# Main loop cut to the groups that hold edges, source-index load split in two, and the layer-norm tail rebalanced between the Scalar and Vector engines

A Trainium2 kernel in raw Bass, reviewed for correctness before it was run.

## The reference

~~~python
import numpy as np
import jax
import jax.numpy as jnp
def _softmax(x, axis=-1):
    return jax.nn.softmax(x, axis=axis)
def _gelu(x):
    return jax.nn.gelu(x, approximate=True)
def _silu(x):
    return jax.nn.silu(x)
def _sigmoid(x):
    return jax.nn.sigmoid(x)
def _layernorm(x, axis=-1, eps=1e-05):
    m = jnp.mean(x, axis=axis, keepdims=True)
    v = jnp.var(x, axis=axis, keepdims=True)
    return (x - m) / jnp.sqrt(v + eps)
def _scatter_add(tgt, idx, src, axis=0):
    return tgt.at[idx].add(src)
def _segment_sum(src, seg, n):
    return jax.ops.segment_sum(src, seg, n)
kernel_name = 'mk_gnn_resnorm_d1_gnn_r8_5393a1'
def setup_inputs(seed: int=0):
    np.random.seed(seed)
    _w = jnp.asarray
    def _rec_inputs():
        import jax
        import jax.numpy as jnp
        _gk = jax.random.key(seed)
        x = -0.000202 + 1 * jax.random.normal(jax.random.fold_in(_gk, 1), (6250, 128), jnp.float32)
        _s = jax.random.randint(jax.random.fold_in(_gk, 2), (100000,), 0, 6250, jnp.int32)
        _d = jax.random.randint(jax.random.fold_in(_gk, 3), (100000,), 0, 6250, jnp.int32)
        _loop = jnp.arange(6250, dtype=jnp.int32)
        src = jnp.concatenate([_s, _d, _loop])
        dst = jnp.concatenate([_d, _s, _loop])
        _o = jnp.argsort(dst, stable=True)
        src = src[_o]
        dst = dst[_o]
        edge_attr_32 = 0.000196303 + 1.00016 * jax.random.normal(jax.random.fold_in(_gk, 12), (206250, 32), jnp.float32)
        edge_attr_32_n2 = 0.000196303 + 1.00016 * jax.random.normal(jax.random.fold_in(_gk, 13), (206250, 32), jnp.float32)
        edge_weight = jax.random.uniform(jax.random.fold_in(_gk, 14), (206250,), jnp.float32, 0.0, 0.999999)
        return (x, src, dst, edge_attr_32, edge_attr_32_n2, edge_weight)
    x, src, dst, edge_attr_32, edge_attr_32_n2, edge_weight = _rec_inputs()
    def _L0_gnn_setup():
        import jax, jax.numpy as jnp
        import numpy as np
        N_NODES = 6250
        N_EDGES = 100000
        D = 128
        D_RAD = 32
        D_SPH = 32
        NUM_HEADS = 8
        HEAD_DIM = D // NUM_HEADS
        AVG_NUM_NEIGHBORS = 16.0
        key = jax.random.key(seed)
        ks = jax.random.split(key, 17)
        s = lambda fan_in: 1.0 / np.sqrt(fan_in)
        return {'node_feats': jax.random.normal(ks[0], (N_NODES, D), jnp.float32), 'edge_feats': jax.random.normal(ks[1], (N_EDGES, D_RAD), jnp.float32), 'chi_scalar': jax.random.normal(ks[2], (N_EDGES, D_SPH), jnp.float32), 'cutoffs': jax.random.uniform(ks[3], (N_EDGES,), jnp.float32), 'senders': jax.random.randint(ks[4], (N_EDGES,), 0, N_NODES, jnp.int32), 'receivers': jax.random.randint(ks[5], (N_EDGES,), 0, N_NODES, jnp.int32), 'rad_W1': jax.random.normal(ks[6], (D_RAD, D), jnp.float32) * s(D_RAD), 'rad_b1': jnp.zeros((D,), jnp.float32), 'rad_W2': jax.random.normal(ks[7], (D, D), jnp.float32) * s(D), 'rad_b2': jnp.zeros((D,), jnp.float32), 'sph_W1': jax.random.normal(ks[8], (D_SPH, D), jnp.float32) * s(D_SPH), 'sph_b1': jnp.zeros((D,), jnp.float32), 'sph_W2': jax.random.normal(ks[9], (D, D), jnp.float32) * s(D), 'sph_b2': jnp.zeros((D,), jnp.float32), 'Wq': jax.random.normal(ks[10], (D, D), jnp.float32) * s(D), 'Wk': jax.random.normal(ks[11], (D, D), jnp.float32) * s(D), 'Wv': jax.random.normal(ks[12], (D, D), jnp.float32) * s(D)}
    _L0_gnn_all = _L0_gnn_setup()
    _L0_gnn_in = {k: v for k, v in _L0_gnn_all.items() if k in ('rad_W1', 'rad_b1', 'rad_W2', 'rad_b2', 'sph_W1', 'sph_b1', 'sph_W2', 'sph_b2', 'Wq', 'Wk', 'Wv')}
    del _L0_gnn_all
    return {'x': x, 'src': src, 'dst': dst, 'edge_attr_32': edge_attr_32, 'edge_attr_32_n2': edge_attr_32_n2, 'edge_weight': edge_weight, 'L0_gnn_rad_W1': _L0_gnn_in['rad_W1'], 'L0_gnn_rad_b1': _L0_gnn_in['rad_b1'], 'L0_gnn_rad_W2': _L0_gnn_in['rad_W2'], 'L0_gnn_rad_b2': _L0_gnn_in['rad_b2'], 'L0_gnn_sph_W1': _L0_gnn_in['sph_W1'], 'L0_gnn_sph_b1': _L0_gnn_in['sph_b1'], 'L0_gnn_sph_W2': _L0_gnn_in['sph_W2'], 'L0_gnn_sph_b2': _L0_gnn_in['sph_b2'], 'L0_gnn_Wq': _L0_gnn_in['Wq'], 'L0_gnn_Wk': _L0_gnn_in['Wk'], 'L0_gnn_Wv': _L0_gnn_in['Wv']}
def reference(x, src, dst, edge_attr_32, edge_attr_32_n2, edge_weight, L0_gnn_rad_W1, L0_gnn_rad_b1, L0_gnn_rad_W2, L0_gnn_rad_b2, L0_gnn_sph_W1, L0_gnn_sph_b1, L0_gnn_sph_W2, L0_gnn_sph_b2, L0_gnn_Wq, L0_gnn_Wk, L0_gnn_Wv):
    import jax
    import jax.numpy as jnp
    def _L0_gnn_ref(node_feats, edge_feats, chi_scalar, cutoffs, senders, receivers, rad_W1, rad_b1, rad_W2, rad_b2, sph_W1, sph_b1, sph_W2, sph_b2, Wq, Wk, Wv):
        import jax, jax.numpy as jnp
        import numpy as np
        N_NODES = 6250
        N_EDGES = 100000
        D = 128
        D_RAD = 32
        D_SPH = 32
        NUM_HEADS = 8
        HEAD_DIM = D // NUM_HEADS
        AVG_NUM_NEIGHBORS = 16.0
        n_nodes = node_feats.shape[0]
        w_ij = jax.nn.silu(edge_feats @ rad_W1 + rad_b1) @ rad_W2 + rad_b2
        w_ij = w_ij + (jax.nn.silu(chi_scalar @ sph_W1 + sph_b1) @ sph_W2 + sph_b2)
        w_ij = w_ij.reshape(-1, NUM_HEADS, HEAD_DIM)
        q_i = (node_feats @ Wq).reshape(-1, NUM_HEADS, HEAD_DIM)[receivers]
        k_j = (node_feats @ Wk).reshape(-1, NUM_HEADS, HEAD_DIM)[senders]
        alpha = (q_i * w_ij * k_j).sum(axis=-1) / jnp.sqrt(jnp.float32(HEAD_DIM))
        alpha = alpha * cutoffs[:, None]
        v_j = (node_feats @ Wv)[senders].reshape(-1, NUM_HEADS, HEAD_DIM)
        out = jax.ops.segment_sum(alpha[..., None] * v_j, receivers, num_segments=n_nodes) / AVG_NUM_NEIGHBORS
        return out.reshape(-1, NUM_HEADS * HEAD_DIM)
    x = _layernorm(x + _L0_gnn_ref(x, edge_attr_32, edge_attr_32_n2, edge_weight, src, dst, L0_gnn_rad_W1, L0_gnn_rad_b1, L0_gnn_rad_W2, L0_gnn_rad_b2, L0_gnn_sph_W1, L0_gnn_sph_b1, L0_gnn_sph_W2, L0_gnn_sph_b2, L0_gnn_Wq, L0_gnn_Wk, L0_gnn_Wv), axis=-1)
    return x
_drawn_inputs = setup_inputs
def setup_inputs(seed=0):
    import zlib
    import numpy as np
    out = dict(_drawn_inputs(seed))
    spreads = {'L0_gnn_rad_b1': (0.0, 0.646),
     'L0_gnn_rad_b2': (0.0, 0.392),
     'L0_gnn_sph_b1': (0.0, 0.578),
     'L0_gnn_sph_b2': (0.0, 0.361)}
    factors = {}
    for name, (base, spread) in spreads.items():
        noise = np.random.default_rng([zlib.crc32(name.encode()), seed]).standard_normal(out[name].shape)
        drawn = base * np.exp(spread * noise) if base else spread * noise
        out[name] = jnp.asarray(drawn.astype(out[name].dtype))
    for name, factor in factors.items():
        out[name] = (out[name] * factor).astype(out[name].dtype)
    return out
~~~

## The kernel before

This version passed the check below.

~~~python
import concourse.bass as bass
from concourse import mybir
from contextlib import ExitStack
D = 128
H = 8
HD = 16
R = 32
G = 512
TG = G // 128
W = 32
NPART = 3
WP = W * NPART
def groups(n_edges):
    ng = -(-n_edges // G)
    return ng + (-ng) % 4
def gnn_program(nc, xT, srcT, dstT, dstB, dst0, cutT, ef, w1, b1, w2r, w2s, b2r, b2s, wq, wk, wv, cst, out):
    f32 = mybir.dt.float32
    f32r = mybir.dt.float32r
    bf16 = mybir.dt.bfloat16
    i32 = mybir.dt.int32
    i16 = mybir.dt.int16
    ALU = mybir.AluOpType
    ACT = mybir.ActivationFunctionType
    AX = mybir.AxisListType
    N = xT.shape[1]
    NG = dst0.shape[0]
    T = NG * TG
    NC = -(-N // 128)
    NW = -(-N // W)
    NQ = -(-(max(NW * W, N + W)) // 128) * 128
    NF = N // 128
    TAIL = N - NF * 128
    DR = NG // 4
    assert NQ < 32768 and DR <= 128 and N >= 128
    KS, ES, DS, QS, ZS, HS, MS, OS = 11, 7, 6, 6, 6, 2, 4, 3
    kvtab = nc.dram_tensor("kvtab", [NC * 128, 2 * D], f32, kind="Internal").ap()
    qtab = nc.dram_tensor("qtab", [NQ, NPART * D], bf16, kind="Internal").ap()
    dst16 = nc.dram_tensor("dst16", [NG, G], i16, kind="Internal").ap()
    ctx = ExitStack()
    with ctx:
        def sb(name, shape, dt):
            return ctx.enter_context(nc.sbuf_tensor(name, shape, dt))
        def sem(name):
            return nc.alloc_semaphore(name)
        sp, pool, act, dve, pe = nc.sync, nc.gpsimd, nc.scalar, nc.vector, nc.tensor
        bank = [ctx.enter_context(nc.psum_tensor(f"bank{i}", [128, 512], f32)) for i in range(8)]
        HB = bank[0:3]
        WB = bank[3:5]
        QB = bank[5:7]
        SB = bank[7]
        accT = sb("accT", [128, NQ], f32)
        srcS = sb("srcS", [128, T], i32)
        cutS = sb("cutS", [128, T], f32)
        rel = sb("rel", [128, T], f32)
        base = sb("base", [128, NG], f32)
        basep = sb("basep", [WP, NG], f32)
        basei = sb("basei", [1, NG], i32)
        npass = sb("npass", [1, 1], i32)
        cS = sb("cS", [128, 1 + W + 3 + 128], f32)
        pidx = cS[0:WP, 0:1]
        iota = cS[:, 1:1 + W]
        pmask = cS[0:3, 1 + W:4 + W]
        centre = cS[:, 4 + W:4 + W + 128]
        W1H = sb("W1H", [128, 2, D], f32r)
        W1L = sb("W1L", [128, 2, D], f32r)
        W2r = sb("W2r", [D, D], f32)
        W2s = sb("W2s", [D, D], f32)
        B1 = sb("B1", [D, 2], f32)
        b2p = sb("b2p", [3, 512], bf16)
        ones3 = sb("ones3", [3, 128], bf16)
        ones = sb("ones", [128, 128], f32)
        eps = sb("eps", [128, 1], f32)
        kvt = sb("kvt", [128, KS, TG, 2 * D], f32)
        eft = sb("eft", [128, ES, G], f32)
        zt = sb("zt", [128, ZS, G], f32r)
        dbt = sb("dbt", [WP, DS, G], i16)
        qwt = sb("qwt", [WP, QS, D], bf16)
        ot = sb("ot", [WP, OS, G], bf16)
        oh = sb("oh", [128, MS, TG, W], f32)
        hs = sb("hs", [128, HS, 2, G], f32)
        t1 = sb("t1", [128, 2, TG, D], f32)
        t2 = sb("t2", [128, 2, TG, D], f32)
        al = sb("al", [128, 2, TG, H], f32)
        ac = sb("ac", [128, 2, TG, H], f32)
        msg = sb("msg", [128, MS, TG, D], f32)
        with ExitStack() as pre:
            def psb(name, shape, dt):
                return pre.enter_context(nc.sbuf_tensor(name, shape, dt))
            WA = psb("WA", [D, 3 * D], f32)
            w1f = psb("w1f", [128, 2, D], f32)
            dsti = psb("dsti", [128, T], i32)
            dbi = psb("dbi", [DR, 4 * G], i32)
            db16 = psb("db16", [DR, 4 * G], i16)
            d0i = psb("d0i", [128, NG], i32)
            KN, QN = 8, 6
            qx = psb("qx", [128, QN, 4, NPART, D], bf16)
            def kvs(b, n):
                return kvt[:, b % KN, 0:n, :]
            def qs(b):
                return qx[:, b % QN, :, :, :]
            d0f = psb("d0f", [128, NG], f32)
            mm = psb("mm", [128, 8], f32)
            b2w = psb("b2w", [3, 4 * D], f32)
            b2t = psb("b2t", [3, 3 * D], bf16)
            zq = psb("zq", [128, NPART * D], bf16)
            s_dst, s_tab, s_wkv, s_wq, s_set, s_eps, s_z, s_d, s_bad, s_badp, s_np, s_win = [
                sem(f"s_{n}") for n in ("dst", "tab", "wkv", "wq", "set", "eps", "z", "d", "bad", "badp",
                                        "np", "win")]
            s_kvp, s_kvc, s_qp, s_q1, s_r0, s_q2, s_q3, s_w1, s_db, s_zo, s_do, s_par, s_dbi, s_cut, s_src = [
                sem(f"s_{n}") for n in ("kvp", "kvc", "qp", "q1", "r0", "q2", "q3", "w1", "db", "zo", "do",
                                        "par", "dbi", "cut", "src")]
            s_kvo = [sem(f"s_kvo{i}") for i in range(KN)]
            s_qo = [sem(f"s_qo{i}") for i in range(QN)]
            NK = -(-NC // 2)
            NQB = -(-NC // 4)
            XC = 1024
            cuts = list(range(0, N, XC))
            s_xt = [sem(f"s_xt{i}") for i in range(len(cuts))]
            sp.dma_start(WA[:, 0:D], wk).then_inc(s_wkv, 16)
            sp.dma_start(WA[:, D:2 * D], wv).then_inc(s_wkv, 16)
            for i, c in enumerate(cuts):
                e = min(N, c + XC)
                sp.dma_start(accT[:, c:e], xT[:, c:e]).then_inc(s_xt[i], 16)
            sp.dma_start(WA[:, 2 * D:3 * D], wq).then_inc(s_wq, 16)
            act.dma_start(d0i[:, :], dst0.rearrange("(a n) -> a n", a=1).broadcast_to([128, NG])).then_inc(s_dst, 16)
            n_par = 0
            for o, i in ((cS[:, :], cst), (w1f[:, :, :], w1),
                         (b2w[:, 0:D], b2r.rearrange("(a n) -> a n", a=1).broadcast_to([3, D])),
                         (b2w[:, D:2 * D], b2s.rearrange("(a n) -> a n", a=1).broadcast_to([3, D]))):
                act.dma_start(o, i).then_inc(s_par, 16)
                n_par += 16
            act.dma_start(dsti[:, :], dstT).then_inc(s_dst, 16)
            act.dma_start(srcS[:, :], srcT).then_inc(s_src, 16)
            pool.memset(accT[:, N:NQ], 0.0).then_inc(s_set, 1)
            pool.memset(ones[:, :], 1.0).then_inc(s_set, 1)
            pool.memset(ones3[:, :], 1.0).then_inc(s_set, 1)
            pool.memset(zq[:, :], 0.0).then_inc(s_z, 1)
            pool.memset(eps[:, :], 1e-5).then_inc(s_eps, 1)
            def xload(c):
                return min((c + 1) * 128 - 1, N - 1) // XC
            pe.wait_ge(s_set, 3)
            pe.wait_ge(s_wkv, 32)
            seen = -1
            for c in range(NC):
                if xload(c) > seen:
                    seen = xload(c)
                    pe.wait_ge(s_xt[seen], 16)
                b, j = c // 2, c % 2
                if j == 0 and b >= 3:
                    pe.wait_ge(s_kvc, b - 2)
                m = pe.matmul(HB[b % 3][:, j * 256:(j + 1) * 256], accT[:, c * 128:(c + 1) * 128], WA[:, 0:2 * D],
                              start=True, stop=True)
                if j == 1 or c == NC - 1:
                    m.then_inc(s_kvp, 1)
                if c == NC * 5 // 8:
                    pe.wait_ge(s_bad, 1)
                    pe.matmul(SB[:, 0:1], ones[:, :], mm[:, 4:5], start=True, stop=True).then_inc(s_badp, 1)
            pe.wait_ge(s_wq, 16)
            for c in range(NC):
                b, j = c // 4, c % 4
                if j == 0 and b >= 2:
                    pe.wait_ge(s_r0, b - 1)
                m = pe.matmul(QB[b % 2][:, j * 128:(j + 1) * 128], accT[:, c * 128:(c + 1) * 128],
                              WA[:, 2 * D:3 * D], start=True, stop=True)
                if j == 3 or c == NC - 1:
                    m.then_inc(s_qp, 1)
            for b in range(NK):
                n = min(2, NC - 2 * b)
                act.wait_ge(s_kvp, b + 1)
                if b >= KN:
                    act.wait_ge(s_kvo[b % KN], 16 * (b // KN))
                act.activation(kvs(b, n), HB[b % 3][:, 0:n * 256].rearrange("p (a f) -> p a f", a=n),
                               ACT.Copy).then_inc(s_kvc, 1)
            def qpart(b, i):
                return qs(b)[:, 0:min(4, NC - 4 * b), i, :]
            def qleft(t, b):
                return t[:, b % 2, 0:min(4, NC - 4 * b), :]
            def qfull(b):
                n = min(4, NC - 4 * b)
                return QB[b % 2][:, 0:n * D].rearrange("p (a f) -> p a f", a=n)
            for b in range(NQB + 1):
                if b < NQB:
                    act.wait_ge(s_qp, b + 1)
                    if b >= QN:
                        act.wait_ge(s_qo[b % QN], 16 * (b // QN))
                    act.activation(qpart(b, 0), qfull(b), ACT.Copy).then_inc(s_q1, 1)
                if b >= 1:
                    act.wait_ge(s_r0, b)
                    act.activation(qpart(b - 1, 1), qleft(t1, b - 1), ACT.Copy).then_inc(s_q2, 1)
            dch = [0]
            def link(ins):
                dch[0] += 1
                ins.then_inc(s_d, 1)
                dve.wait_ge(s_d, dch[0])
            def grouped(t):
                return t.rearrange("p (g t) -> p g t", t=TG)
            def spread(t):
                return t[:, :].rearrange("p (g a) -> p g a", a=1).broadcast_to([128, NG, TG])
            dve.wait_ge(s_dst, 32)
            link(dve.tensor_copy(d0f[:, :], d0i[:, :]))
            link(dve.tensor_tensor(grouped(rel[:, :]), grouped(dsti[:, :]), spread(d0f), ALU.subtract))
            link(dve.tensor_reduce(mm[:, 0:1], rel[:, :], AX.X, ALU.min))
            link(dve.tensor_reduce(mm[:, 1:2], rel[:, :], AX.X, ALU.max))
            link(dve.tensor_scalar(mm[:, 2:3], mm[:, 0:1], 0.0, None, ALU.is_lt))
            link(dve.tensor_scalar(mm[:, 3:4], mm[:, 1:2], W - 0.5, None, ALU.is_gt))
            dve.tensor_tensor(mm[:, 4:5], mm[:, 2:3], mm[:, 3:4], ALU.add).then_inc(s_bad, 1)
            dve.wait_ge(s_par, n_par)
            link(dve.tensor_copy(W1H[:, :, :], w1f[:, :, :]))
            dve.tensor_tensor(W1L[:, :, :], w1f[:, :, :], W1H[:, :, :].bitcast(f32), ALU.subtract).then_inc(s_w1, 1)
            bs, br_, bt = b2w[:, 2 * D:3 * D], b2w[:, 3 * D:4 * D], b2t[:, :]
            link(dve.tensor_tensor(bs, b2w[:, 0:D], b2w[:, D:2 * D], ALU.add))
            link(dve.tensor_copy(bt[:, 0:D], bs))
            link(dve.tensor_tensor(br_, bs, bt[:, 0:D], ALU.subtract))
            link(dve.tensor_copy(bt[:, D:2 * D], br_))
            link(dve.tensor_tensor(bs, br_, bt[:, D:2 * D], ALU.subtract))
            link(dve.tensor_copy(bt[:, 2 * D:3 * D], bs))
            for i in range(3):
                link(dve.tensor_scalar(b2w[:, i * D:(i + 1) * D], bt[:, i * D:(i + 1) * D], pmask[:, i:i + 1], None,
                                       ALU.mult))
            link(dve.tensor_tensor(b2w[:, 0:D], b2w[:, 0:D], b2w[:, D:2 * D], ALU.add))
            link(dve.tensor_tensor(b2w[:, 0:D], b2w[:, 0:D], b2w[:, 2 * D:3 * D], ALU.add))
            for i in range(4):
                dve.tensor_copy(b2p[:, i * D:(i + 1) * D], b2w[:, 0:D]).then_inc(s_w1, 1)
            dve.wait_ge(s_badp, 1)
            link(dve.tensor_scalar(mm[:, 5:6], SB[:, 0:1], 0.5, None, ALU.is_lt))
            link(dve.tensor_scalar(mm[:, 6:7], mm[:, 5:6], -(NW - 1.0), float(NW), ALU.mult, ALU.add))
            dve.tensor_copy(npass[:, :], mm[0:1, 6:7]).then_inc(s_np, 1)
            link(dve.tensor_scalar(base[:, :], d0f[:, :], mm[:, 5:6], None, ALU.mult))
            dve.tensor_tensor(grouped(rel[:, :]), grouped(dsti[:, :]), spread(base), ALU.subtract).then_inc(s_win, 1)
            dve.tensor_scalar(basep[:, :], base[0:WP, :], pidx, None, ALU.add).then_inc(s_win, 1)
            dve.tensor_copy(basei[:, :], base[0:1, :]).then_inc(s_win, 1)
            for b in range(NQB + 1):
                if b < NQB:
                    dve.wait_ge(s_q1, b + 1)
                    if b >= 2:
                        dve.wait_ge(s_q3, b - 1)
                    dve.tensor_tensor(qleft(t1, b), qfull(b), qpart(b, 0), ALU.subtract).then_inc(s_r0, 1)
                if b >= 1:
                    dve.wait_ge(s_q2, b)
                    dve.tensor_tensor(qpart(b - 1, 2), qleft(t1, b - 1), qpart(b - 1, 1), ALU.subtract).then_inc(s_q3, 1)
                if b == min(3, NQB):
                    dve.wait_ge(s_dbi, 16)
                    dve.tensor_copy(db16[:, :], dbi[:, :]).then_inc(s_db, 1)
                if b == min(5, NQB):
                    dve.wait_ge(s_cut, 16)
                    dve.tensor_scalar(cutS[:, :], cutS[:, :], 1.0 / 64.0, None, ALU.mult).then_inc(s_win, 1)
            nkv, nqo = [0] * KN, [0] * QN
            for b in range(NK):
                n = min(2, NC - 2 * b)
                sp.wait_ge(s_kvc, b + 1)
                sp.dma_start(kvtab[b * 256:b * 256 + n * 128, :].rearrange("(a p) f -> p a f", p=128),
                             kvs(b, n)).then_inc(s_kvo[b % KN], 16)
                nkv[b % KN] += 16
            sp.dma_start(dbi[:, :], dstB.rearrange("(p a) n -> p (a n)", a=4)).then_inc(s_dbi, 16)
            sp.dma_start(cutS[:, :], cutT).then_inc(s_cut, 16)
            for o, i in ((W2r[:, :], w2r), (W2s[:, :], w2s), (B1[:, :], b1)):
                sp.dma_start(o, i).then_inc(s_tab, 16)
            sp.wait_ge(s_z, 1)
            for r in range(NC * 128, NQ, 128):
                sp.dma_start(qtab[r:r + 128, :], zq[:, :]).then_inc(s_zo, 16)
            for b in range(NQB):
                n = min(4, NC - 4 * b)
                if b == min(3, NQB - 1):
                    sp.wait_ge(s_db, 1)
                    sp.dma_start(dst16.rearrange("(p a) n -> p (a n)", a=4), db16[:, :]).then_inc(s_do, 16)
                sp.wait_ge(s_q3, b + 1)
                sp.dma_start(qtab[b * 512:b * 512 + n * 128, :].rearrange("(a p) f -> p a f", p=128),
                             qs(b)[:, 0:n, :, :].rearrange("p a c f -> p a (c f)")).then_inc(s_qo[b % QN], 16)
                nqo[b % QN] += 16
            dve.wait_ge(s_win, 4)
            dve.wait_ge(s_do, 16)
            for i in range(KN):
                pool.wait_ge(s_kvo[i], nkv[i])
            pool.wait_ge(s_src, 16)
            sp.wait_ge(s_win, 4)
            pe.wait_ge(s_w1, 5)
            dve.wait_ge(s_set, 3)
            for eng in (sp, pool, act, pe, dve):
                eng.wait_ge(s_np, 1)
        passes = nc.values_load(npass[0:1, 0:1], min_val=1, max_val=NW)
        first = sem("m_first")
        m_kv = [sem(f"m_kv{i}") for i in range(KS)]
        m_ef = [sem(f"m_ef{i}") for i in range(ES)]
        m_db = [sem(f"m_db{i}") for i in range(DS)]
        m_qw = [sem(f"m_qw{i}") for i in range(QS)]
        m_x, m_z, m_l1, m_si, m_w, m_q, m_ot, m_oh = [
            sem(f"m_{n}") for n in ("x", "z", "l1", "si", "w", "q", "ot", "oh")]
        m_t1, m_t2, m_rd, m_al, m_msg, m_sc, m_acc, m_up = [
            sem(f"m_{n}") for n in ("t1", "t2", "rd", "al", "msg", "sc", "acc", "up")]
        last = sem("m_last")
        sems = range(first.num, last.num + 1)
        sp_base = [sp.alloc_register(f"sp_base{i}") for i in range(4)]
        dve_base = [dve.alloc_register(f"dve_base{i}") for i in range(4)]
        with nc.Fori(0, passes):
            def window_start(eng, regs, g):
                if g % 4 == 0:
                    eng.load(regs, basei[0:1, g:g + 4])
                return eng.snap(regs[g % 4], min_val=0, max_val=NQ - W)
            def features(p):
                if p >= ES:
                    sp.wait_ge(m_z, 2 * (p - ES + 1))
                sp.dma_start(eft[:, p % ES, :], ef[p, :, :]).then_inc(m_ef[p % ES], 16)
            AHEAD = 4
            for p in range(min(AHEAD, NG // 2)):
                features(p)
            for g in range(NG):
                if g % 2 == 0 and g // 2 + AHEAD < NG // 2:
                    features(g // 2 + AHEAD)
                if g == 0:
                    sp.wait_ge(s_do, 16)
                if g >= DS:
                    sp.wait_ge(m_ot, g - DS + 1)
                sp.dma_start(dbt[:, g % DS, :], dst16[g:g + 1, :].broadcast_to([WP, G])).then_inc(m_db[g % DS], 16)
                if g == 0:
                    for i in range(QN):
                        sp.wait_ge(s_qo[i], nqo[i])
                    sp.wait_ge(s_zo, 16 * len(range(NC * 128, NQ, 128)))
                if g >= QS:
                    sp.wait_ge(m_q, g - QS + 1)
                at = window_start(sp, sp_base, g)
                sp.dma_start(qwt[:, g % QS, :],
                             qtab[bass.ds(at, W), :].rearrange("n (c f) -> (n c) f", c=NPART)
                             ).then_inc(m_qw[g % QS], 16)
            for g in range(NG):
                if g >= KS:
                    pool.wait_ge(m_msg, g - KS + 1)
                for t in range(TG):
                    pool.indirect_dma_start(
                        kvt[:, g % KS, t, :], None, kvtab,
                        bass.IndirectOffsetOnAxis(ap=srcS[:, g * TG + t:g * TG + t + 1], axis=0),
                    ).then_inc(m_kv[g % KS], 16)
            def half(g):
                return 64 * (g % 2), 64 - 64 * (g % 2)
            def head(g):
                a, _ = half(g)
                p = g // 2
                act.wait_ge(m_ef[p % ES], 16 * (p // ES + 1))
                if g >= ZS:
                    act.wait_ge(m_l1, 2 * (g - ZS + 1))
                act.activation(zt[a:a + 64, g % ZS, :], eft[a:a + 64, p % ES, :], ACT.Copy).then_inc(m_x, 1)
            def rest(g):
                a, b = half(g)
                dve.wait_ge(m_x, g + 1)
                dve.tensor_tensor(zt[b:b + 64, g % ZS, :], eft[a:a + 64, g // 2 % ES, :],
                                  zt[a:a + 64, g % ZS, :].bitcast(f32), ALU.subtract).then_inc(m_z, 1)
            def l1(g):
                pe.wait_ge(m_z, g + 1)
                for j in range(2):
                    i = 2 * g + j
                    if j == 1 and g >= 1:
                        pe.wait_ge(m_si, 2 * g)
                    pe.matmul(HB[i % 3][:, :], W1H[:, j, :], zt[:, g % ZS, :], start=True, stop=False)
                    pe.matmul(HB[i % 3][:, :], W1L[:, j, :], zt[:, g % ZS, :], start=False,
                              stop=True).then_inc(m_l1, 1)
            def gq(g):
                if g == 0:
                    pe.wait_ge(s_q3, NQB)
                    pe.wait_ge(s_tab, 48)
                if g >= 2:
                    pe.wait_ge(m_t2, g - 1)
                pe.wait_ge(m_qw[g % QS], 16 * (g // QS + 1))
                pe.wait_ge(m_ot, g + 1)
                for t in range(TG):
                    m = pe.matmul(QB[g % 2][:, t * D:(t + 1) * D], ot[:, g % OS, t * 128:(t + 1) * 128],
                                  qwt[:, g % QS, :], start=True, stop=True)
                m.then_inc(m_q, 1)
            def l2(g):
                if g == NG - 1:
                    pe.wait_ge(m_si, 2 * NG)
                for j, w2 in ((0, W2r), (1, W2s)):
                    for t in range(TG):
                        pe.matmul(WB[g % 2][:, t * D:(t + 1) * D], hs[:, g % HS, j, t * 128:(t + 1) * 128],
                                  w2[:, :], start=(j == 0 and t == 0), stop=False, skip_group_check=True)
                pe.matmul(WB[g % 2][:, :], ones3[:, :], b2p[:, :], start=False, stop=True,
                          skip_group_check=True).then_inc(m_w, 1)
            def scat(g):
                pe.wait_ge(m_msg, g + 1)
                if g >= 1:
                    pe.wait_ge(m_acc, g)
                for t in range(TG):
                    m = pe.matmul(SB[:, 0:W], msg[:, g % MS, t, :], oh[:, g % MS, t, :],
                                  start=(t == 0), stop=(t == TG - 1))
                m.then_inc(m_sc, 1)
            l1(0)
            for g in range(NG + 3):
                if g >= 3:
                    scat(g - 3)
                if g + 1 < NG:
                    l1(g + 1)
                if g < NG:
                    gq(g)
                    l2(g)
            def silu(g):
                if g == 0:
                    act.wait_ge(s_tab, 48)
                if g >= HS:
                    act.wait_ge(m_w, g - HS + 1)
                for j in range(2):
                    i = 2 * g + j
                    act.wait_ge(m_l1, i + 1)
                    act.activation(hs[:, g % HS, j, :], HB[i % 3][:, :], ACT.Silu,
                                   bias=B1[:, j:j + 1]).then_inc(m_si, 1)
            head(0)
            head(1)
            head(2)
            head(3)
            for g in range(NG):
                if g + 4 < NG:
                    head(g + 4)
                silu(g)
            def window_T(g):
                dve.wait_ge(m_db[g % DS], 16 * (g // DS + 1))
                if g >= OS:
                    dve.wait_ge(m_q, g - OS + 1)
                dve.tensor_scalar(ot[:, g % OS, :], dbt[:, g % DS, :], basep[:, g:g + 1], None,
                                  ALU.is_equal).then_inc(m_ot, 1)
            def window(g):
                if g >= MS:
                    dve.wait_ge(m_sc, g - MS + 1)
                dve.tensor_tensor(oh[:, g % MS, :, :],
                                  iota.rearrange("p (a w) -> p a w", a=1).broadcast_to([128, TG, W]),
                                  rel[:, g * TG:(g + 1) * TG].rearrange("p (t a) -> p t a", a=1)
                                  .broadcast_to([128, TG, W]), ALU.is_equal).then_inc(m_oh, 1)
            def accumulate(g):
                at = window_start(dve, dve_base, g)
                dve.wait_ge(m_sc, g + 1)
                if g >= 1:
                    dve.wait_ge(m_acc, g)
                dve.tensor_tensor(accT[:, bass.ds(at, W)], accT[:, bass.ds(at, W)], SB[:, 0:W],
                                  ALU.add).then_inc(m_acc, 1)
            def next_windows():
                dve.wait_ge(m_q, NG)
                dve.wait_ge(m_oh, NG)
                dve.tensor_scalar(base[:, :], base[:, :], float(W), None, ALU.add).then_inc(m_up, 1)
                dve.tensor_scalar(basep[:, :], basep[:, :], float(W), None, ALU.add).then_inc(m_up, 1)
                dve.tensor_scalar(rel[:, :], rel[:, :], -float(W), None, ALU.add).then_inc(m_up, 1)
                dve.wait_ge(m_up, 3)
                dve.tensor_copy(basei[:, :], base[0:1, :]).then_inc(m_up, 1)
            def tiles(t):
                return t.rearrange("p (t f) -> p t f", t=TG)
            rest(0)
            rest(1)
            rest(2)
            window_T(0)
            window_T(1)
            for g in range(NG + 2):
                if g < NG:
                    s = g % 2
                    dve.wait_ge(m_kv[g % KS], 16 * TG * (g // KS + 1))
                    dve.wait_ge(m_w, g + 1)
                    dve.tensor_tensor(t1[:, s, :, :], tiles(WB[s][:, :]), kvt[:, g % KS, :, 0:D],
                                      ALU.mult).then_inc(m_t1, 1)
                    if g + 2 < NG:
                        window_T(g + 2)
                    dve.wait_ge(m_t1, g + 1)
                    dve.wait_ge(m_q, g + 1)
                    dve.tensor_tensor(t2[:, s, :, :], tiles(QB[s][:, :]), t1[:, s, :, :], ALU.mult).then_inc(m_t2, 1)
                    if g + 3 < NG:
                        rest(g + 3)
                    dve.wait_ge(m_t2, g + 1)
                    dve.tensor_reduce(al[:, s, :, :].rearrange("p t h -> p (t h)"),
                                      t2[:, s, :, :].rearrange("p t (h d) -> p (t h) d", h=H),
                                      AX.X, ALU.add).then_inc(m_rd, 1)
                    window(g)
                if g == NG:
                    next_windows()
                if g >= 2:
                    accumulate(g - 2)
                if g < NG:
                    dve.wait_ge(m_rd, g + 1)
                    dve.tensor_tensor(ac[:, s, :, :], al[:, s, :, :],
                                      cutS[:, g * TG:(g + 1) * TG].rearrange("p (t a) -> p t a", a=1)
                                      .broadcast_to([128, TG, H]), ALU.mult).then_inc(m_al, 1)
                    dve.wait_ge(m_al, g + 1)
                    dve.tensor_tensor(msg[:, g % MS, :, :].rearrange("p t (h d) -> p t h d", h=H),
                                      kvt[:, g % KS, :, D:2 * D].rearrange("p t (h d) -> p t h d", h=H),
                                      ac[:, s, :, :].rearrange("p t (h a) -> p t h a", a=1)
                                      .broadcast_to([128, TG, H, HD]), ALU.mult).then_inc(m_msg, 1)
            dve.wait_ge(m_acc, NG)
            dve.wait_ge(m_up, 4)
            for i in range(KS):
                pool.wait_ge(m_kv[i], 16 * TG * len(range(i, NG, KS)))
            pool.dma_reset(range(m_kv[0].num, m_kv[-1].num + 1))
            nc.all_engine_barrier(sems_to_clear=sems)
        with ExitStack() as fin:
            def fsb(name, shape, dt):
                return fin.enter_context(nc.sbuf_tensor(name, shape, dt))
            y = fsb("y", [128, NC, D], f32)
            sq = fsb("sq", [128, 2, 4, D], f32)
            ss = fsb("ss", [128, NC], f32)
            sd = fsb("sd", [128, NC], f32)
            rs = fsb("rs", [128, NC], f32)
            f_t, f_sq, f_ss, f_sd, f_rs, f_yd, f_ya, f_out = [
                sem(f"f_{n}") for n in ("t", "sq", "ss", "sd", "rs", "yd", "ya", "out")]
            NB = -(-NC // 4)
            def chunks(b):
                return slice(4 * b, min(NC, 4 * b + 4))
            def count(b):
                return chunks(b).stop - 4 * b
            def centred(b):
                return bank[b % 8][:, 0:count(b) * D].rearrange("p (a f) -> p a f", a=count(b))
            def on_act(b):
                return b % 4 == 2
            def wait_scaled(eng, b):
                if on_act(b):
                    eng.wait_ge(f_ya, sum(count(i) for i in range(b + 1) if on_act(i)))
                else:
                    eng.wait_ge(f_yd, sum(not on_act(i) for i in range(b + 1)))
            for b in range(NB):
                if b >= 8:
                    wait_scaled(pe, b - 8)
                for j in range(count(b)):
                    c = 4 * b + j
                    m = pe.matmul(bank[b % 8][:, j * D:(j + 1) * D], accT[:, c * 128:(c + 1) * 128], centre,
                                  start=True, stop=True)
                m.then_inc(f_t, 1)
            def square(b):
                act.wait_ge(f_t, b + 1)
                if b >= 2:
                    act.wait_ge(f_ss, b - 1)
                act.activation(sq[:, b % 2, 0:count(b), :], centred(b), ACT.Square).then_inc(f_sq, 1)
            def root(b):
                act.wait_ge(f_ss, b + 1)
                act.activation(sd[:, chunks(b)], ss[:, chunks(b)], ACT.Sqrt, bias=eps[:, :],
                               scale=1.0 / D).then_inc(f_sd, 1)
            def scale_act(b):
                act.wait_ge(f_rs, b + 1)
                for j in range(count(b)):
                    c = 4 * b + j
                    act.activation(y[:, c, :], bank[b % 8][:, j * D:(j + 1) * D], ACT.Identity,
                                   scale=rs[:, c:c + 1]).then_inc(f_ya, 1)
            act.wait_ge(s_eps, 1)
            for b in range(NB + 3):
                if b < NB:
                    square(b)
                if 1 <= b <= NB:
                    root(b - 1)
                if b >= 3 and on_act(b - 3):
                    scale_act(b - 3)
            def sum_squares(b):
                dve.wait_ge(f_sq, b + 1)
                dve.tensor_reduce(ss[:, chunks(b)], sq[:, b % 2, 0:count(b), :], AX.X, ALU.add).then_inc(f_ss, 1)
            def scale(b):
                dve.wait_ge(f_sd, b + 1)
                dve.reciprocal(rs[:, chunks(b)], sd[:, chunks(b)]).then_inc(f_rs, 1)
                if not on_act(b):
                    dve.wait_ge(f_rs, b + 1)
                    dve.tensor_tensor(y[:, chunks(b), :], centred(b),
                                      rs[:, chunks(b)].rearrange("p (c a) -> p c a", a=1)
                                      .broadcast_to([128, count(b), D]), ALU.mult).then_inc(f_yd, 1)
            for b in range(NB + 2):
                if b < NB:
                    sum_squares(b)
                if b >= 2:
                    scale(b - 2)
            no = 0
            for b in range(NB):
                wait_scaled(sp, b)
                e = min(chunks(b).stop, NF)
                if e > 4 * b:
                    sp.dma_start(out[4 * b * 128:e * 128, :].rearrange("(c p) f -> p c f", p=128),
                                 y[:, 4 * b:e, :]).then_inc(f_out, 16)
                    no += 16
                if chunks(b).stop > NF:
                    sp.dma_start(out[NF * 128:N, :], y[0:TAIL, NF, :]).then_inc(f_out, 16)
                    no += 16
            sp.wait_ge(f_out, no)
def kernel(x, src, dst, edge_attr_32, edge_attr_32_n2, edge_weight, L0_gnn_rad_W1, L0_gnn_rad_b1, L0_gnn_rad_W2,
           L0_gnn_rad_b2, L0_gnn_sph_W1, L0_gnn_sph_b1, L0_gnn_sph_W2, L0_gnn_sph_b2, L0_gnn_Wq, L0_gnn_Wk, L0_gnn_Wv):
    import numpy as np
    import concourse.bacc as bacc
    from concourse.bass_utils import run_bass_kernel_spmd
    n_nodes, n_edges = x.shape[0], src.shape[0]
    ng = groups(n_edges)
    pad = ng * G - n_edges
    def arr(a):
        return np.ascontiguousarray(a)
    def edge_cols(a, mode):
        a = np.pad(arr(a), (0, pad), mode=mode)
        return arr(a.reshape(ng * TG, 128).T)
    def feat(a):
        a = np.pad(arr(a), ((0, pad), (0, 0)))
        return a.reshape(ng, G, R).transpose(0, 2, 1)
    cst = np.zeros((128, 1 + W + 3 + 128), np.float32)
    cst[:, 0] = np.arange(128) // NPART
    cst[:, 1:1 + W] = np.arange(W)
    cst[0:3, 1 + W:4 + W] = np.eye(3)
    cst[:, 4 + W:] = np.eye(128) - 1.0 / D
    w1 = np.zeros((4, R, 2, D), np.float32)
    w1[0::2, :, 0, :] = arr(L0_gnn_rad_W1)
    w1[1::2, :, 1, :] = arr(L0_gnn_sph_W1)
    w1 = w1.reshape(128, 2, D)
    dst_pad = np.pad(arr(dst), (0, pad), mode="edge")
    data = {
        "xT": arr(arr(x).T),
        "srcT": edge_cols(src, "constant"),
        "dstT": edge_cols(dst, "edge"),
        "dstB": arr(dst_pad.reshape(ng, G)),
        "dst0": arr(dst_pad[::G]),
        "cutT": edge_cols(edge_weight, "constant"),
        "ef": arr(np.concatenate([feat(edge_attr_32), feat(edge_attr_32_n2)], 1).reshape(ng // 2, 128, G)),
        "w1": w1,
        "b1": arr(np.stack([arr(L0_gnn_rad_b1), arr(L0_gnn_sph_b1)], 1)),
        "w2r": arr(L0_gnn_rad_W2), "w2s": arr(L0_gnn_sph_W2), "b2r": arr(L0_gnn_rad_b2), "b2s": arr(L0_gnn_sph_b2),
        "wq": arr(L0_gnn_Wq), "wk": arr(L0_gnn_Wk), "wv": arr(L0_gnn_Wv), "cst": cst,
    }
    nc = bacc.Bacc("TRN2", target_bir_lowering=False, num_devices=1)
    args = {n: nc.dram_tensor(f"in_{n}", a.shape, mybir.dt.from_np(a.dtype), kind="ExternalInput").ap()
            for n, a in data.items()}
    out = nc.dram_tensor("out_0", (n_nodes, D), mybir.dt.float32, kind="ExternalOutput").ap()
    gnn_program(nc, out=out, **args)
    r = run_bass_kernel_spmd(nc, [{f"in_{n}": a for n, a in data.items()}], core_ids=[0])
    return r.results[0]["out_0"]
~~~

## The change

The main loop should run only over the `NE` groups that hold real edges, not over the count padded to a multiple of four. The source indices load in two pieces, so that the gathers of the first sixteen groups need only a small early transfer and the rest arrives behind the k/v table stores. In the tail, two of every three blocks get their sums of squares from the Scalar engine's accumulator output, the Vector engine does all the scaling, and the result is staged in the gather buffer, which is idle by then. The window-base copy moves to the end of the pass, off the path of the last accumulations.

~~~diff
--- before.py
+++ after.py
@@ -12,9 +12,9 @@
 WP = W * NPART
 def groups(n_edges):
     ng = -(-n_edges // G)
     return ng + (-ng) % 4
-def gnn_program(nc, xT, srcT, dstT, dstB, dst0, cutT, ef, w1, b1, w2r, w2s, b2r, b2s, wq, wk, wv, cst, out):
+def gnn_program(nc, n_edges, xT, srcT, dstT, dstB, dst0, cutT, ef, w1, b1, w2r, w2s, b2r, b2s, wq, wk, wv, cst, out):
     f32 = mybir.dt.float32
     f32r = mybir.dt.float32r
     bf16 = mybir.dt.bfloat16
     i32 = mybir.dt.int32
@@ -30,8 +30,11 @@
     NQ = -(-(max(NW * W, N + W)) // 128) * 128
     NF = N // 128
     TAIL = N - NF * 128
     DR = NG // 4
+    NE = -(-n_edges // G)
+    SE = TG * min(16, NG // 2)
+    NP = -(-NE // 2)
     assert NQ < 32768 and DR <= 128 and N >= 128
     KS, ES, DS, QS, ZS, HS, MS, OS = 11, 7, 6, 6, 6, 2, 4, 3
     kvtab = nc.dram_tensor("kvtab", [NC * 128, 2 * D], f32, kind="Internal").ap()
     qtab = nc.dram_tensor("qtab", [NQ, NPART * D], bf16, kind="Internal").ap()
@@ -105,11 +108,11 @@
             zq = psb("zq", [128, NPART * D], bf16)
             s_dst, s_tab, s_wkv, s_wq, s_set, s_eps, s_z, s_d, s_bad, s_badp, s_np, s_win = [
                 sem(f"s_{n}") for n in ("dst", "tab", "wkv", "wq", "set", "eps", "z", "d", "bad", "badp",
                                         "np", "win")]
-            s_kvp, s_kvc, s_qp, s_q1, s_r0, s_q2, s_q3, s_w1, s_db, s_zo, s_do, s_par, s_dbi, s_cut, s_src = [
+            s_kvp, s_kvc, s_qp, s_q1, s_r0, s_q2, s_q3, s_w1, s_db, s_zo, s_do, s_par, s_dbi, s_cut, s_src, s_src2 = [
                 sem(f"s_{n}") for n in ("kvp", "kvc", "qp", "q1", "r0", "q2", "q3", "w1", "db", "zo", "do",
-                                        "par", "dbi", "cut", "src")]
+                                        "par", "dbi", "cut", "src", "src2")]
             s_kvo = [sem(f"s_kvo{i}") for i in range(KN)]
             s_qo = [sem(f"s_qo{i}") for i in range(QN)]
             NK = -(-NC // 2)
             NQB = -(-NC // 4)
@@ -129,9 +132,9 @@
                          (b2w[:, D:2 * D], b2s.rearrange("(a n) -> a n", a=1).broadcast_to([3, D]))):
                 act.dma_start(o, i).then_inc(s_par, 16)
                 n_par += 16
             act.dma_start(dsti[:, :], dstT).then_inc(s_dst, 16)
-            act.dma_start(srcS[:, :], srcT).then_inc(s_src, 16)
+            act.dma_start(srcS[:, 0:SE], srcT[:, 0:SE]).then_inc(s_src, 16)
             pool.memset(accT[:, N:NQ], 0.0).then_inc(s_set, 1)
             pool.memset(ones[:, :], 1.0).then_inc(s_set, 1)
             pool.memset(ones3[:, :], 1.0).then_inc(s_set, 1)
             pool.memset(zq[:, :], 0.0).then_inc(s_z, 1)
@@ -250,8 +253,9 @@
                 sp.wait_ge(s_kvc, b + 1)
                 sp.dma_start(kvtab[b * 256:b * 256 + n * 128, :].rearrange("(a p) f -> p a f", p=128),
                              kvs(b, n)).then_inc(s_kvo[b % KN], 16)
                 nkv[b % KN] += 16
+            sp.dma_start(srcS[:, SE:T], srcT[:, SE:T]).then_inc(s_src2, 16)
             sp.dma_start(dbi[:, :], dstB.rearrange("(p a) n -> p (a n)", a=4)).then_inc(s_dbi, 16)
             sp.dma_start(cutS[:, :], cutT).then_inc(s_cut, 16)
             for o, i in ((W2r[:, :], w2r), (W2s[:, :], w2s), (B1[:, :], b1)):
                 sp.dma_start(o, i).then_inc(s_tab, 16)
@@ -300,12 +304,12 @@
                 if p >= ES:
                     sp.wait_ge(m_z, 2 * (p - ES + 1))
                 sp.dma_start(eft[:, p % ES, :], ef[p, :, :]).then_inc(m_ef[p % ES], 16)
             AHEAD = 4
-            for p in range(min(AHEAD, NG // 2)):
+            for p in range(min(AHEAD, NP)):
                 features(p)
-            for g in range(NG):
-                if g % 2 == 0 and g // 2 + AHEAD < NG // 2:
+            for g in range(NE):
+                if g % 2 == 0 and g // 2 + AHEAD < NP:
                     features(g // 2 + AHEAD)
                 if g == 0:
                     sp.wait_ge(s_do, 16)
                 if g >= DS:
@@ -320,9 +324,11 @@
                 at = window_start(sp, sp_base, g)
                 sp.dma_start(qwt[:, g % QS, :],
                              qtab[bass.ds(at, W), :].rearrange("n (c f) -> (n c) f", c=NPART)
                              ).then_inc(m_qw[g % QS], 16)
-            for g in range(NG):
+            for g in range(NE):
+                if g == SE // TG:
+                    pool.wait_ge(s_src2, 16)
                 if g >= KS:
                     pool.wait_ge(m_msg, g - KS + 1)
                 for t in range(TG):
                     pool.indirect_dma_start(
@@ -364,10 +370,10 @@
                     m = pe.matmul(QB[g % 2][:, t * D:(t + 1) * D], ot[:, g % OS, t * 128:(t + 1) * 128],
                                   qwt[:, g % QS, :], start=True, stop=True)
                 m.then_inc(m_q, 1)
             def l2(g):
-                if g == NG - 1:
-                    pe.wait_ge(m_si, 2 * NG)
+                if g == NE - 1:
+                    pe.wait_ge(m_si, 2 * NE)
                 for j, w2 in ((0, W2r), (1, W2s)):
                     for t in range(TG):
                         pe.matmul(WB[g % 2][:, t * D:(t + 1) * D], hs[:, g % HS, j, t * 128:(t + 1) * 128],
                                   w2[:, :], start=(j == 0 and t == 0), stop=False, skip_group_check=True)
@@ -381,14 +387,14 @@
                     m = pe.matmul(SB[:, 0:W], msg[:, g % MS, t, :], oh[:, g % MS, t, :],
                                   start=(t == 0), stop=(t == TG - 1))
                 m.then_inc(m_sc, 1)
             l1(0)
-            for g in range(NG + 3):
+            for g in range(NE + 3):
                 if g >= 3:
                     scat(g - 3)
-                if g + 1 < NG:
+                if g + 1 < NE:
                     l1(g + 1)
-                if g < NG:
+                if g < NE:
                     gq(g)
                     l2(g)
             def silu(g):
                 if g == 0:
@@ -403,10 +409,10 @@
             head(0)
             head(1)
             head(2)
             head(3)
-            for g in range(NG):
-                if g + 4 < NG:
+            for g in range(NE):
+                if g + 4 < NE:
                     head(g + 4)
                 silu(g)
             def window_T(g):
                 dve.wait_ge(m_db[g % DS], 16 * (g // DS + 1))
@@ -428,46 +434,44 @@
                     dve.wait_ge(m_acc, g)
                 dve.tensor_tensor(accT[:, bass.ds(at, W)], accT[:, bass.ds(at, W)], SB[:, 0:W],
                                   ALU.add).then_inc(m_acc, 1)
             def next_windows():
-                dve.wait_ge(m_q, NG)
-                dve.wait_ge(m_oh, NG)
+                dve.wait_ge(m_q, NE)
+                dve.wait_ge(m_oh, NE)
                 dve.tensor_scalar(base[:, :], base[:, :], float(W), None, ALU.add).then_inc(m_up, 1)
                 dve.tensor_scalar(basep[:, :], basep[:, :], float(W), None, ALU.add).then_inc(m_up, 1)
                 dve.tensor_scalar(rel[:, :], rel[:, :], -float(W), None, ALU.add).then_inc(m_up, 1)
-                dve.wait_ge(m_up, 3)
-                dve.tensor_copy(basei[:, :], base[0:1, :]).then_inc(m_up, 1)
             def tiles(t):
                 return t.rearrange("p (t f) -> p t f", t=TG)
             rest(0)
             rest(1)
             rest(2)
             window_T(0)
             window_T(1)
-            for g in range(NG + 2):
-                if g < NG:
+            for g in range(NE + 2):
+                if g < NE:
                     s = g % 2
                     dve.wait_ge(m_kv[g % KS], 16 * TG * (g // KS + 1))
                     dve.wait_ge(m_w, g + 1)
                     dve.tensor_tensor(t1[:, s, :, :], tiles(WB[s][:, :]), kvt[:, g % KS, :, 0:D],
                                       ALU.mult).then_inc(m_t1, 1)
-                    if g + 2 < NG:
+                    if g + 2 < NE:
                         window_T(g + 2)
                     dve.wait_ge(m_t1, g + 1)
                     dve.wait_ge(m_q, g + 1)
                     dve.tensor_tensor(t2[:, s, :, :], tiles(QB[s][:, :]), t1[:, s, :, :], ALU.mult).then_inc(m_t2, 1)
-                    if g + 3 < NG:
+                    if g + 3 < NE:
                         rest(g + 3)
                     dve.wait_ge(m_t2, g + 1)
                     dve.tensor_reduce(al[:, s, :, :].rearrange("p t h -> p (t h)"),
                                       t2[:, s, :, :].rearrange("p t (h d) -> p (t h) d", h=H),
                                       AX.X, ALU.add).then_inc(m_rd, 1)
                     window(g)
-                if g == NG:
+                if g == NE:
                     next_windows()
                 if g >= 2:
                     accumulate(g - 2)
-                if g < NG:
+                if g < NE:
                     dve.wait_ge(m_rd, g + 1)
                     dve.tensor_tensor(ac[:, s, :, :], al[:, s, :, :],
                                       cutS[:, g * TG:(g + 1) * TG].rearrange("p (t a) -> p t a", a=1)
                                       .broadcast_to([128, TG, H]), ALU.mult).then_inc(m_al, 1)
@@ -475,88 +479,87 @@
                     dve.tensor_tensor(msg[:, g % MS, :, :].rearrange("p t (h d) -> p t h d", h=H),
                                       kvt[:, g % KS, :, D:2 * D].rearrange("p t (h d) -> p t h d", h=H),
                                       ac[:, s, :, :].rearrange("p t (h a) -> p t h a", a=1)
                                       .broadcast_to([128, TG, H, HD]), ALU.mult).then_inc(m_msg, 1)
-            dve.wait_ge(m_acc, NG)
+            dve.wait_ge(m_up, 3)
+            dve.tensor_copy(basei[:, :], base[0:1, :]).then_inc(m_up, 1)
+            dve.wait_ge(m_acc, NE)
             dve.wait_ge(m_up, 4)
             for i in range(KS):
-                pool.wait_ge(m_kv[i], 16 * TG * len(range(i, NG, KS)))
+                pool.wait_ge(m_kv[i], 16 * TG * len(range(i, NE, KS)))
             pool.dma_reset(range(m_kv[0].num, m_kv[-1].num + 1))
             nc.all_engine_barrier(sems_to_clear=sems)
         with ExitStack() as fin:
             def fsb(name, shape, dt):
                 return fin.enter_context(nc.sbuf_tensor(name, shape, dt))
-            y = fsb("y", [128, NC, D], f32)
-            sq = fsb("sq", [128, 2, 4, D], f32)
+            assert NC * D <= KS * TG * 2 * D
+            y = kvt[:, :, :, :].rearrange("p k t f -> p (k t f)")[:, 0:NC * D].rearrange("p (c f) -> p c f", c=NC)
+            sq = fsb("sq", [128, NC, D], f32)
             ss = fsb("ss", [128, NC], f32)
             sd = fsb("sd", [128, NC], f32)
             rs = fsb("rs", [128, NC], f32)
-            f_t, f_sq, f_ss, f_sd, f_rs, f_yd, f_ya, f_out = [
-                sem(f"f_{n}") for n in ("t", "sq", "ss", "sd", "rs", "yd", "ya", "out")]
+            f_t, f_sq, f_ss, f_sd, f_rs, f_y, f_out = [
+                sem(f"f_{n}") for n in ("t", "sq", "ss", "sd", "rs", "y", "out")]
             NB = -(-NC // 4)
             def chunks(b):
                 return slice(4 * b, min(NC, 4 * b + 4))
             def count(b):
                 return chunks(b).stop - 4 * b
             def centred(b):
                 return bank[b % 8][:, 0:count(b) * D].rearrange("p (a f) -> p a f", a=count(b))
-            def on_act(b):
-                return b % 4 == 2
-            def wait_scaled(eng, b):
-                if on_act(b):
-                    eng.wait_ge(f_ya, sum(count(i) for i in range(b + 1) if on_act(i)))
+            def by_dve(b):
+                return b % 3 == 2
+            def wait_summed(eng, b):
+                if by_dve(b):
+                    eng.wait_ge(f_ss, sum(by_dve(i) for i in range(b + 1)))
                 else:
-                    eng.wait_ge(f_yd, sum(not on_act(i) for i in range(b + 1)))
+                    eng.wait_ge(f_sq, b + 1)
             for b in range(NB):
                 if b >= 8:
-                    wait_scaled(pe, b - 8)
+                    pe.wait_ge(f_y, b - 7)
                 for j in range(count(b)):
                     c = 4 * b + j
                     m = pe.matmul(bank[b % 8][:, j * D:(j + 1) * D], accT[:, c * 128:(c + 1) * 128], centre,
                                   start=True, stop=True)
                 m.then_inc(f_t, 1)
             def square(b):
                 act.wait_ge(f_t, b + 1)
-                if b >= 2:
-                    act.wait_ge(f_ss, b - 1)
-                act.activation(sq[:, b % 2, 0:count(b), :], centred(b), ACT.Square).then_inc(f_sq, 1)
+                if by_dve(b):
+                    act.activation(sq[:, chunks(b), :], centred(b), ACT.Square).then_inc(f_sq, 1)
+                else:
+                    for j in range(count(b)):
+                        c = 4 * b + j
+                        m = act.activation(sq[:, c, :], bank[b % 8][:, j * D:(j + 1) * D], ACT.Square,
+                                           accum_out=ss[:, c:c + 1])
+                    m.then_inc(f_sq, 1)
             def root(b):
-                act.wait_ge(f_ss, b + 1)
+                wait_summed(act, b)
                 act.activation(sd[:, chunks(b)], ss[:, chunks(b)], ACT.Sqrt, bias=eps[:, :],
                                scale=1.0 / D).then_inc(f_sd, 1)
-            def scale_act(b):
-                act.wait_ge(f_rs, b + 1)
-                for j in range(count(b)):
-                    c = 4 * b + j
-                    act.activation(y[:, c, :], bank[b % 8][:, j * D:(j + 1) * D], ACT.Identity,
-                                   scale=rs[:, c:c + 1]).then_inc(f_ya, 1)
             act.wait_ge(s_eps, 1)
-            for b in range(NB + 3):
+            for b in range(NB + 1):
                 if b < NB:
                     square(b)
-                if 1 <= b <= NB:
+                if b >= 1:
                     root(b - 1)
-                if b >= 3 and on_act(b - 3):
-                    scale_act(b - 3)
             def sum_squares(b):
                 dve.wait_ge(f_sq, b + 1)
-                dve.tensor_reduce(ss[:, chunks(b)], sq[:, b % 2, 0:count(b), :], AX.X, ALU.add).then_inc(f_ss, 1)
+                dve.tensor_reduce(ss[:, chunks(b)], sq[:, chunks(b), :], AX.X, ALU.add).then_inc(f_ss, 1)
             def scale(b):
                 dve.wait_ge(f_sd, b + 1)
                 dve.reciprocal(rs[:, chunks(b)], sd[:, chunks(b)]).then_inc(f_rs, 1)
-                if not on_act(b):
-                    dve.wait_ge(f_rs, b + 1)
-                    dve.tensor_tensor(y[:, chunks(b), :], centred(b),
-                                      rs[:, chunks(b)].rearrange("p (c a) -> p c a", a=1)
-                                      .broadcast_to([128, count(b), D]), ALU.mult).then_inc(f_yd, 1)
-            for b in range(NB + 2):
-                if b < NB:
+                dve.wait_ge(f_rs, b + 1)
+                dve.tensor_tensor(y[:, chunks(b), :], centred(b),
+                                  rs[:, chunks(b)].rearrange("p (c a) -> p c a", a=1)
+                                  .broadcast_to([128, count(b), D]), ALU.mult).then_inc(f_y, 1)
+            for b in range(NB + 1):
+                if b < NB and by_dve(b):
                     sum_squares(b)
-                if b >= 2:
-                    scale(b - 2)
+                if b >= 1:
+                    scale(b - 1)
             no = 0
             for b in range(NB):
-                wait_scaled(sp, b)
+                sp.wait_ge(f_y, b + 1)
                 e = min(chunks(b).stop, NF)
                 if e > 4 * b:
                     sp.dma_start(out[4 * b * 128:e * 128, :].rearrange("(c p) f -> p c f", p=128),
                                  y[:, 4 * b:e, :]).then_inc(f_out, 16)
@@ -607,7 +610,7 @@
     nc = bacc.Bacc("TRN2", target_bir_lowering=False, num_devices=1)
     args = {n: nc.dram_tensor(f"in_{n}", a.shape, mybir.dt.from_np(a.dtype), kind="ExternalInput").ap()
             for n, a in data.items()}
     out = nc.dram_tensor("out_0", (n_nodes, D), mybir.dt.float32, kind="ExternalOutput").ap()
-    gnn_program(nc, out=out, **args)
+    gnn_program(nc, n_edges, out=out, **args)
     r = run_bass_kernel_spmd(nc, [{f"in_{n}": a for n, a in data.items()}], core_ids=[0])
     return r.results[0]["out_0"]
~~~

## The check

The check is the build for the chip, then a run in the instruction-level simulator with its race detector on. The run must end, and the outputs must be finite and agree with the reference within bounds. The ways it can end:

A. it passes
B. a data race: two accesses to the same memory (SBUF, PSUM or DRAM) that nothing orders, a PSUM bank conflict among them
C. a semaphore race: a wait that different increments can meet, or an increment or clear that is not ordered with a wait and can change what the wait sees
D. deadlock or hang: instructions wait on each other for ever, whether the build finds the cycle, the simulator stops, or the run times out
E. NaN or inf turns up in an output or on the way
F. wrong values: finite, but they differ from the reference by more than the check allows
G. a read of memory that was never written or still holds another tile's data, or an access out of bounds
H. the build refuses the kernel: no space, an operand or instruction that the hardware rules do not allow, or a check of the builder such as low-precision accumulation
I. the chip stops the program with an error

## The review, before the run

Sizes: 206250 edges give NE = 403, NG = 404, T = 1616, SE = 64 and NP = 202. 6250 nodes give NC = 49, NF = 48 and NB = 13.

**Dropped group.** 403·512 = 206336, so group 402 holds the last real edges and 86 pads with cutoff 0. Group 403 was padding only and added zero. `basei`, `rel`, `cutS` and `dst16` stay NG wide, so the load `basei[0:1, g:g+4]` at g = 400 stays in bounds.

**Counts with an odd NE.**
- `features` runs to p = 201, which carries group 402. Its largest wait is `m_z` ≥ 390, out of 403 increments.
- `l2(402)` waits for `m_si` ≥ 806, and 403 calls of `silu` give exactly that.
- `scat` ends at NE-1 and `m_acc` reaches 403.
- `m_kv` gets 64 per use, and the final waits use `len(range(i, NE, KS))`, the same range the gathers cover.
- Every `m_db`, `m_qw` and `m_ef` transfer is consumed by a wait before the barrier clears the range.

**Base update.** `basei` is now copied after the last `accumulate`. The Sync engine's last load precedes the `qwt` transfer behind `m_qw`, the matmul behind it and `m_q` = NE, which the Vector engine has waited for. Its own last load is at g = 400, before the copy. `m_up` goes 3, then 4, and both values are awaited.

**Split `srcS`.** Columns 0:64 are guarded by `s_src`. Columns 64:1616 are guarded by `pool.wait_ge(s_src2, 16)` at g = 16, the first group to read column 64. The byte ranges are disjoint, each semaphore has one transfer, and `s_src2` lies outside the cleared range, so later passes also satisfy it. The second transfer depends on nothing in the loop.

**`y` over `kvt`.** It needs 49·128 = 6272 floats of 11264. The Pool engine waits for every gather, and the barrier orders those writes and the Vector reads before the tail. The output transfers wait for `f_y`. `sq` at 25 KB replaces the old `y`, and the tail region shrinks.

**Least trusted place: `accum_out=ss[:, c:c+1]` with one increment per block.** Only the last of up to four activations raises `f_sq`, and `root` then reads all four columns of `ss`. The Trainium skill's VectorE page warns that a Scalar accumulator output read by the next instruction without a semaphore is stale. Here `wait_summed` has the Scalar engine wait for `f_sq` ≥ b+1. The skill's PSUM page calls the Scalar queue strict FIFO, so the last completion covers the earlier ones. The passing kernel already relied on this on the Vector engine: `scat` reads `oh` after waiting for `m_msg`, an increment on a later instruction. `ss` is not cleared first, so the accumulator output must overwrite. That is its ordinary meaning, and each column is written once.

**Tail ordering.** `f_sq` rises once per block on both branches. `f_ss` rises only at b = 2, 5, 8, 11, and `wait_summed` counts exactly those. Bank b%8 is read by `square(b)`, then by `scale(b)` behind `f_sd`, so the two engines never read it together. The Tensor engine reuses it after `f_y` ≥ b-7, which is `scale(b-8)`. `sq` no longer rotates, so its old reuse wait is not needed.

**Tail deadlock.** `square(b)` needs `f_t` b+1, which needs `scale(b-8)`. `sum_squares(b)` precedes `scale(b-1)`, but its `square(b)` does not need that scale. `root` and `scale` both reach block 12. No cycle remains.

**Numerics.** The sums stay in fp32, with the same `1/D` scale and epsilon bias. Zero columns past node 6250 give sqrt(eps), and those rows are not stored.

A 0.88, B 0.03, C 0.02, D 0.01, E 0.01, F 0.02, G 0.01, H 0.02, I 0.00

Forecast: A

## The result

The version passed the check.

## Which parts matter

Each of these was run through the same check:

- the change without its part at lines 385 to 438 (from `for g in range(NG + 3):`) of the kernel before: deadlocked ("DeadlockException: Deadlock detected! / simulate(): machine quiescent with 16 timeline(s) still parked — deadlock: /   core 0 I-21600: parked on DeviceAcquire { device: Engine { engine: PE, component: WAIT_STAGE }, role: OTHER, parts: DeviceParts { mask: 65535, mode: 0 } }")

## Why

**The loop bounds had to move together.** The sizes are NE = 403 and NG = 404. The window loads, the gathers and the Scalar, Vector and Tensor engine loops all stop at NE, and so do the closing waits; feature loads stop at NP = 202 pairs, which here equals the old `NG // 2`. The run with lines 385 to 438 left out shows what a partial move does. There the Tensor and Scalar loops and the two waits in `next_windows` stayed at NG, the base copy stayed inside it, and the other loops used NE. It deadlocked.

By the code, `if g + 3 < NE:` makes `rest(402)` the last call, so `m_z` ends at 403. In Tensor trip g = 402, `l1(g + 1)` comes before `gq(g)` and `l2(g)`. With the old bound it is `l1(403)`, whose `pe.wait_ge(m_z, g + 1)` asks for 404, and no later statement raises `m_z`.

`l2(402)` stands behind that wait. The Vector engine in its trip 402 stops at `dve.wait_ge(m_w, g + 1)` for 403, which `l2(402)` would supply. The message names the PE wait stage, which fits, but it does not name the semaphore. `next_windows` would also have asked for `m_q` and `m_oh` of 404, out of reach.

**The last `hs` read.** For most groups, `l2(g)` is covered by `l1(g + 1)`, whose second half waits for `m_si` ≥ 2(g+1). The last group has no following `l1`, so `if g == NE - 1:` with `pe.wait_ge(m_si, 2 * NE)` orders `silu(402)` before `l2(402)`. Leaving NG there would have removed that order (not run).

**The base copy.** `accumulate` loads four registers at each g divisible by 4. Here its last load is in `accumulate(400)`, called in Vector trip 402, before `next_windows` in trip 403. The old place would also have been safe for this NE. With NE mod 4 equal to 1 or 2, the last load would come after `next_windows`, so the move is what keeps the copy behind that load for those counts (not run). The Sync engine's last load is covered by `m_q`.

**The split index load.** SE is 64 columns, so group 16 is the first to read the second piece. `if g == SE // TG:` with `pool.wait_ge(s_src2, 16)` stands before that group's gathers. A later group in that test would have let gathers read those columns ahead of this wait (not run).

**The tail.** `y` takes 6272 of `kvt`'s 11264 floats per partition. The waits on `m_kv` and `nc.all_engine_barrier(sems_to_clear=sems)` close every earlier use.

In the blocks summed by the Scalar engine, only the last activation raises `f_sq`. `wait_summed` makes `root` wait for that increment, and the engine's queue is in order. Both `accum_out` and the Vector reduce write `ss`, in different columns. `f_ss` rises only in blocks 2, 5, 8 and 11, and the wait counts only those. A wait of b+1 on `f_ss` would have asked for too many (not run).

A bank is read by `square(b)`, then by `scale(b)` behind `f_sd`. If a block eight later writes it again, that block first passes `pe.wait_ge(f_y, b - 7)`, where b is the later block's number.

**Not settled.** No run shows more than one pass, so the new base may never have been used. No run leaves out the index split or the tail alone, so their safety rests on the full pass and on reading.

## On a chip

The pass leaves open whether one increment on the last of four accumulating activations covers the accumulator outputs of the earlier three on silicon. The Trainium skill's VectorE page reports a Scalar accumulator output read stale as the next instruction's `scale` operand without a semaphore; the code does wait on `f_sq`, but nothing shown measures this exact pattern.

## The review in hindsight

The forecast was right. The deciding step was "Counts with an odd NE", which set several waits of the shortened loops against their increments, most with real numbers. The run with a part left out deadlocked, and by the code just such a mismatch explains it, `m_z` stopping at 403.

One step rested on less than a line of code: `ss` "must overwrite. That is its ordinary meaning" was assumed. The pass supports it in the simulator, where an accumulating `ss` would have started from whatever the memory held.

The review also gives `l2(402)` its count of 806 without saying why the wait exists. It replaces the cover that `l1(g + 1)` gives every other group. The remark on `basei` is correct but does not note that for NE = 403 the old place would have been safe too.

## What to carry to other kernels

When a trip count is reduced, list every engine's loop, every look-ahead call and every closing wait, and check that the largest value each wait asks for is one that some loop still produces. The run with part of the bounds left at the old count deadlocked, although that count is larger by only one. Look hardest at calls that run ahead, such as `l1(g + 1)`, because they can reach a missing increment first and hold up the work behind them.
